# Layer 3 edge-row gather: two buffers of sixteen columns, with the previous batch's spill issued in the middle of a batch

A Trainium2 kernel in raw Bass, reviewed for correctness before it was run.

## The reference

~~~python
import numpy as np
import jax
import jax.numpy as jnp
def _softmax(x, axis=-1):
    return jax.nn.softmax(x, axis=axis)
def _gelu(x):
    return jax.nn.gelu(x, approximate=True)
def _silu(x):
    return jax.nn.silu(x)
def _sigmoid(x):
    return jax.nn.sigmoid(x)
def _layernorm(x, axis=-1, eps=1e-05):
    m = jnp.mean(x, axis=axis, keepdims=True)
    v = jnp.var(x, axis=axis, keepdims=True)
    return (x - m) / jnp.sqrt(v + eps)
def _scatter_add(tgt, idx, src, axis=0):
    return tgt.at[idx].add(src)
def _segment_sum(src, seg, n):
    return jax.ops.segment_sum(src, seg, n)
kernel_name = 'mk_gnn_preln_d4_gnn_r16_9c8155'
def setup_inputs(seed: int=0):
    np.random.seed(seed)
    _w = jnp.asarray
    def _rec_inputs():
        import jax
        import jax.numpy as jnp
        _gk = jax.random.key(seed)
        x = -0.0005121 + 1.001 * jax.random.normal(jax.random.fold_in(_gk, 1), (3125, 64), jnp.float32)
        src = jax.random.randint(jax.random.fold_in(_gk, 2), (100000,), 0, 3125, jnp.int32)
        dst = jax.random.randint(jax.random.fold_in(_gk, 3), (100000,), 0, 3125, jnp.int32)
        _o = jnp.argsort(dst, stable=True)
        src = src[_o]
        dst = dst[_o]
        edge_attr_64 = -8.16379e-05 + 0.999858 * jax.random.normal(jax.random.fold_in(_gk, 12), (100000, 64), jnp.float32)
        return (x, src, dst, edge_attr_64)
    x, src, dst, edge_attr_64 = _rec_inputs()
    def _L0_gnn_setup():
        import jax, jax.numpy as jnp
        import numpy as np
        NEG_SLOPE = 0.2
        def _gat_forward(atom_features, edges, W, a, merge_kernel):
            N = atom_features.shape[0]
            U = W.shape[-1]
            src, dst = (edges[:, 0], edges[:, 1])
            h = jnp.einsum('nf,hfu->nhu', atom_features, W)
            a_src = a[:, :U, 0]
            a_dst = a[:, U:, 0]
            alpha_src = jnp.einsum('nhu,hu->nh', h, a_src)
            alpha_dst = jnp.einsum('nhu,hu->nh', h, a_dst)
            scores = jax.nn.leaky_relu(alpha_src[src] + alpha_dst[dst], NEG_SLOPE)
            att = jnp.exp(jnp.clip(scores, -2.0, 2.0))
            att_sum = jax.ops.segment_sum(att, src, num_segments=N)
            att_norm = att / att_sum[src]
            msgs = h[dst] * att_norm[:, :, None]
            out = jax.ops.segment_sum(msgs, src, num_segments=N)
            merged = out.reshape(N, -1)
            return jax.nn.leaky_relu(merged @ merge_kernel, NEG_SLOPE)
        key = jax.random.key(seed)
        ks = jax.random.split(key, 6)
        N, E, F, U, H = (3125, 50000, 64, 64, 8)
        atom_features = jax.random.normal(ks[0], (N, F), dtype=jnp.float32)
        src = jnp.sort(jax.random.randint(ks[1], (E,), 0, N, dtype=jnp.int32))
        dst = jax.random.randint(ks[2], (E,), 0, N, dtype=jnp.int32)
        edges = jnp.stack([src, dst], axis=1)
        W = jax.random.normal(ks[3], (H, F, U), dtype=jnp.float32) * 0.1
        a = jax.random.normal(ks[4], (H, 2 * U, 1), dtype=jnp.float32) * 0.1
        merge_kernel = jax.random.normal(ks[5], (H * U, U), dtype=jnp.float32) * 0.05
        return {'atom_features': atom_features, 'edges': edges, 'W': W, 'a': a, 'merge_kernel': merge_kernel}
    _L0_gnn_all = _L0_gnn_setup()
    _L0_gnn_in = {k: v for k, v in _L0_gnn_all.items() if k in ('W', 'a', 'merge_kernel')}
    del _L0_gnn_all
    def _L1_gnn_setup():
        import jax, jax.numpy as jnp
        import numpy as np
        N_NODES = 6250
        N_EDGES = 78125
        D_IN = 64
        D_HID = 64
        D_OUT = 64
        def sage_conv(x, edge_index, w_l, b_l, w_r):
            src, dst = (edge_index[0], edge_index[1])
            n = x.shape[0]
            msg_sum = jax.ops.segment_sum(x[src], dst, num_segments=n)
            deg = jax.ops.segment_sum(jnp.ones((src.shape[0],), x.dtype), dst, num_segments=n)
            mean = msg_sum / jnp.maximum(deg, 1.0)[:, None]
            return mean @ w_l + b_l + x @ w_r
        key = jax.random.key(seed)
        ks = jax.random.split(key, 8)
        x = jax.random.normal(ks[0], (N_NODES, D_IN), dtype=jnp.float32)
        edge_index = jax.random.randint(ks[1], (2, N_EDGES), 0, N_NODES, dtype=jnp.int64)
        s1 = 1.0 / np.sqrt(D_IN)
        s2 = 1.0 / np.sqrt(D_HID)
        w1_l = jax.random.uniform(ks[2], (D_IN, D_HID), jnp.float32, -s1, s1)
        w1_r = jax.random.uniform(ks[3], (D_IN, D_HID), jnp.float32, -s1, s1)
        b1 = jax.random.uniform(ks[4], (D_HID,), jnp.float32, -s1, s1)
        w2_l = jax.random.uniform(ks[5], (D_HID, D_OUT), jnp.float32, -s2, s2)
        w2_r = jax.random.uniform(ks[6], (D_HID, D_OUT), jnp.float32, -s2, s2)
        b2 = jax.random.uniform(ks[7], (D_OUT,), jnp.float32, -s2, s2)
        return {'x': x, 'edge_index': edge_index, 'w1_l': w1_l, 'b1': b1, 'w1_r': w1_r, 'w2_l': w2_l, 'b2': b2, 'w2_r': w2_r}
    _L1_gnn_all = _L1_gnn_setup()
    _L1_gnn_in = {k: v for k, v in _L1_gnn_all.items() if k in ('w1_l', 'b1', 'w1_r', 'w2_l', 'b2', 'w2_r')}
    del _L1_gnn_all
    def _L2_gnn_setup():
        import jax, jax.numpy as jnp
        import numpy as np
        N_NODES = 6250
        N_EDGES = 100000
        D_IN = 64
        D_OUT = 64
        key = jax.random.key(seed)
        k_h, k_e, k_src, k_dst, k_w = jax.random.split(key, 5)
        h = jax.random.normal(k_h, (N_NODES, D_IN), dtype=jnp.float32)
        e = jax.random.normal(k_e, (N_EDGES, D_IN), dtype=jnp.float32)
        src = jax.random.randint(k_src, (N_EDGES,), 0, N_NODES, dtype=jnp.int32)
        dst = jax.random.randint(k_dst, (N_EDGES,), 0, N_NODES, dtype=jnp.int32)
        W = jax.random.normal(k_w, (D_OUT, 2 * D_IN), dtype=jnp.float32) * (1.0 / np.sqrt(2 * D_IN))
        b = jnp.zeros((D_OUT,), dtype=jnp.float32)
        return {'h': h, 'e': e, 'src': src, 'dst': dst, 'W': W, 'b': b}
    _L2_gnn_all = _L2_gnn_setup()
    _L2_gnn_in = {k: v for k, v in _L2_gnn_all.items() if k in ('W', 'b')}
    del _L2_gnn_all
    def _L3_gnn_setup():
        import jax, jax.numpy as jnp
        import numpy as np
        N, E, D, H = (3125, 31250, 64, 8)
        LN_EPS = 1e-05
        SM_EPS = 1e-16
        SLOPE = 0.2
        def layer_norm(x, g, b):
            mu = jnp.mean(x, axis=-1, keepdims=True)
            var = jnp.mean((x - mu) ** 2, axis=-1, keepdims=True)
            return (x - mu) * jax.lax.rsqrt(var + LN_EPS) * g + b
        key = jax.random.key(seed)
        ks = jax.random.split(key, 12)
        glorot = lambda k, shape: jax.random.normal(k, shape, jnp.float32) * np.sqrt(2.0 / (shape[0] + shape[-1]))
        return {'x': jax.random.normal(ks[0], (N, D), jnp.float32), 'edge_index': jax.random.randint(ks[1], (2, E), 0, N, jnp.int64), 'W_att': glorot(ks[2], (D, H * D)), 'att_src': glorot(ks[3], (H, D)), 'att_dst': glorot(ks[4], (H, D)), 'bias_att': jnp.zeros((D,), jnp.float32), 'W1': glorot(ks[5], (D, 2 * D)), 'b1': jnp.zeros((2 * D,), jnp.float32), 'W2': glorot(ks[6], (2 * D, D)), 'b2': jnp.zeros((D,), jnp.float32), 'ln1_g': jnp.ones((D,), jnp.float32), 'ln1_b': jnp.zeros((D,), jnp.float32), 'ln2_g': jnp.ones((D,), jnp.float32), 'ln2_b': jnp.zeros((D,), jnp.float32)}
    _L3_gnn_all = _L3_gnn_setup()
    _L3_gnn_in = {k: v for k, v in _L3_gnn_all.items() if k in ('W_att', 'att_src', 'att_dst', 'bias_att', 'W1', 'b1', 'W2', 'b2', 'ln1_g', 'ln1_b', 'ln2_g', 'ln2_b')}
    del _L3_gnn_all
    return {'x': x, 'src': src, 'dst': dst, 'edge_attr_64': edge_attr_64, 'L0_gnn_W': _L0_gnn_in['W'], 'L0_gnn_a': _L0_gnn_in['a'], 'L0_gnn_merge_kernel': _L0_gnn_in['merge_kernel'], 'L1_gnn_w1_l': _L1_gnn_in['w1_l'], 'L1_gnn_b1': _L1_gnn_in['b1'], 'L1_gnn_w1_r': _L1_gnn_in['w1_r'], 'L1_gnn_w2_l': _L1_gnn_in['w2_l'], 'L1_gnn_b2': _L1_gnn_in['b2'], 'L1_gnn_w2_r': _L1_gnn_in['w2_r'], 'L2_gnn_W': _L2_gnn_in['W'], 'L2_gnn_b': _L2_gnn_in['b'], 'L3_gnn_W_att': _L3_gnn_in['W_att'], 'L3_gnn_att_src': _L3_gnn_in['att_src'], 'L3_gnn_att_dst': _L3_gnn_in['att_dst'], 'L3_gnn_bias_att': _L3_gnn_in['bias_att'], 'L3_gnn_W1': _L3_gnn_in['W1'], 'L3_gnn_b1': _L3_gnn_in['b1'], 'L3_gnn_W2': _L3_gnn_in['W2'], 'L3_gnn_b2': _L3_gnn_in['b2'], 'L3_gnn_ln1_g': _L3_gnn_in['ln1_g'], 'L3_gnn_ln1_b': _L3_gnn_in['ln1_b'], 'L3_gnn_ln2_g': _L3_gnn_in['ln2_g'], 'L3_gnn_ln2_b': _L3_gnn_in['ln2_b']}
def reference(x, src, dst, edge_attr_64, L0_gnn_W, L0_gnn_a, L0_gnn_merge_kernel, L1_gnn_w1_l, L1_gnn_b1, L1_gnn_w1_r, L1_gnn_w2_l, L1_gnn_b2, L1_gnn_w2_r, L2_gnn_W, L2_gnn_b, L3_gnn_W_att, L3_gnn_att_src, L3_gnn_att_dst, L3_gnn_bias_att, L3_gnn_W1, L3_gnn_b1, L3_gnn_W2, L3_gnn_b2, L3_gnn_ln1_g, L3_gnn_ln1_b, L3_gnn_ln2_g, L3_gnn_ln2_b):
    import jax
    import jax.numpy as jnp
    def _L0_gnn_ref(atom_features, edges, W, a, merge_kernel):
        import jax, jax.numpy as jnp
        import numpy as np
        NEG_SLOPE = 0.2
        def _gat_forward(atom_features, edges, W, a, merge_kernel):
            N = atom_features.shape[0]
            U = W.shape[-1]
            src, dst = (edges[:, 0], edges[:, 1])
            h = jnp.einsum('nf,hfu->nhu', atom_features, W)
            a_src = a[:, :U, 0]
            a_dst = a[:, U:, 0]
            alpha_src = jnp.einsum('nhu,hu->nh', h, a_src)
            alpha_dst = jnp.einsum('nhu,hu->nh', h, a_dst)
            scores = jax.nn.leaky_relu(alpha_src[src] + alpha_dst[dst], NEG_SLOPE)
            att = jnp.exp(jnp.clip(scores, -2.0, 2.0))
            att_sum = jax.ops.segment_sum(att, src, num_segments=N)
            att_norm = att / att_sum[src]
            msgs = h[dst] * att_norm[:, :, None]
            out = jax.ops.segment_sum(msgs, src, num_segments=N)
            merged = out.reshape(N, -1)
            return jax.nn.leaky_relu(merged @ merge_kernel, NEG_SLOPE)
        return _gat_forward(atom_features, edges, W, a, merge_kernel)
    def _L1_gnn_ref(x, edge_index, w1_l, b1, w1_r, w2_l, b2, w2_r):
        import jax, jax.numpy as jnp
        import numpy as np
        N_NODES = 6250
        N_EDGES = 78125
        D_IN = 64
        D_HID = 64
        D_OUT = 64
        def sage_conv(x, edge_index, w_l, b_l, w_r):
            src, dst = (edge_index[0], edge_index[1])
            n = x.shape[0]
            msg_sum = jax.ops.segment_sum(x[src], dst, num_segments=n)
            deg = jax.ops.segment_sum(jnp.ones((src.shape[0],), x.dtype), dst, num_segments=n)
            mean = msg_sum / jnp.maximum(deg, 1.0)[:, None]
            return mean @ w_l + b_l + x @ w_r
        h = jax.nn.relu(sage_conv(x, edge_index, w1_l, b1, w1_r))
        return sage_conv(h, edge_index, w2_l, b2, w2_r)
    def _L2_gnn_ref(h, e, src, dst, W, b):
        import jax, jax.numpy as jnp
        import numpy as np
        N_NODES = 6250
        N_EDGES = 100000
        D_IN = 64
        D_OUT = 64
        n_nodes = h.shape[0]
        msg = h[src] * e
        summed = jax.ops.segment_sum(msg, dst, num_segments=n_nodes)
        cnt = jax.ops.segment_sum(jnp.ones((msg.shape[0],), msg.dtype), dst, num_segments=n_nodes)
        h_N = summed / jnp.maximum(cnt, 1.0)[:, None]
        h_total = jnp.concatenate([h, h_N], axis=1)
        return h_total @ W.T + b
    def _L3_gnn_ref(x, edge_index, W_att, att_src, att_dst, bias_att, W1, b1, W2, b2, ln1_g, ln1_b, ln2_g, ln2_b):
        import jax, jax.numpy as jnp
        import numpy as np
        N, E, D, H = (3125, 31250, 64, 8)
        LN_EPS = 1e-05
        SM_EPS = 1e-16
        SLOPE = 0.2
        def layer_norm(x, g, b):
            mu = jnp.mean(x, axis=-1, keepdims=True)
            var = jnp.mean((x - mu) ** 2, axis=-1, keepdims=True)
            return (x - mu) * jax.lax.rsqrt(var + LN_EPS) * g + b
        n = x.shape[0]
        h = (x @ W_att).reshape(n, H, D)
        a_src = jnp.einsum('nhc,hc->nh', h, att_src)
        a_dst = jnp.einsum('nhc,hc->nh', h, att_dst)
        loops = jnp.arange(n, dtype=edge_index.dtype)
        src = jnp.concatenate([edge_index[0], loops])
        dst = jnp.concatenate([edge_index[1], loops])
        e = a_src[src] + a_dst[dst]
        e = jnp.where(e > 0, e, SLOPE * e)
        m = jax.ops.segment_max(e, dst, num_segments=n)
        e = jnp.exp(e - m[dst])
        s = jax.ops.segment_sum(e, dst, num_segments=n)
        alpha = e / (s[dst] + SM_EPS)
        msg = alpha[:, :, None] * h[src]
        out = jax.ops.segment_sum(msg, dst, num_segments=n)
        att_out = out.mean(axis=1) + bias_att
        x1 = layer_norm(att_out + x, ln1_g, ln1_b)
        ff = jax.nn.relu(x1 @ W1 + b1) @ W2 + b2
        return layer_norm(ff + x1, ln2_g, ln2_b)
    edge_index = jnp.stack([src, dst])
    edge_index_t = jnp.stack([src, dst], axis=1)
    h = jnp.maximum(_layernorm(x, axis=-1), 0.0)
    x = x + _L0_gnn_ref(h, edge_index_t, L0_gnn_W, L0_gnn_a, L0_gnn_merge_kernel)
    h = jnp.maximum(_layernorm(x, axis=-1), 0.0)
    x = x + _L1_gnn_ref(h, edge_index, L1_gnn_w1_l, L1_gnn_b1, L1_gnn_w1_r, L1_gnn_w2_l, L1_gnn_b2, L1_gnn_w2_r)
    h = jnp.maximum(_layernorm(x, axis=-1), 0.0)
    x = x + _L2_gnn_ref(h, edge_attr_64, src, dst, L2_gnn_W, L2_gnn_b)
    h = jnp.maximum(_layernorm(x, axis=-1), 0.0)
    x = x + _L3_gnn_ref(h, edge_index, L3_gnn_W_att, L3_gnn_att_src, L3_gnn_att_dst, L3_gnn_bias_att, L3_gnn_W1, L3_gnn_b1, L3_gnn_W2, L3_gnn_b2, L3_gnn_ln1_g, L3_gnn_ln1_b, L3_gnn_ln2_g, L3_gnn_ln2_b)
    return x
_drawn_inputs = setup_inputs
def setup_inputs(seed=0):
    import zlib
    import numpy as np
    out = dict(_drawn_inputs(seed))
    spreads = {'L2_gnn_b': (0.0, 0.1),
     'L3_gnn_bias_att': (0.0, 0.1),
     'L3_gnn_b1': (0.0, 0.1),
     'L3_gnn_b2': (0.0, 0.1),
     'L3_gnn_ln1_g': (1.0, 0.2),
     'L3_gnn_ln1_b': (0.0, 0.1),
     'L3_gnn_ln2_g': (1.0, 0.2),
     'L3_gnn_ln2_b': (0.0, 0.1)}
    factors = {'L3_gnn_att_src': 8.0, 'L3_gnn_att_dst': 8.0}
    for name, (base, spread) in spreads.items():
        noise = np.random.default_rng([zlib.crc32(name.encode()), seed]).standard_normal(out[name].shape)
        drawn = base * np.exp(spread * noise) if base else spread * noise
        out[name] = jnp.asarray(drawn.astype(out[name].dtype))
    for name, factor in factors.items():
        out[name] = (out[name] * factor).astype(out[name].dtype)
    return out
~~~

## The kernel before

This version passed the check below.

Parts that the change does not touch are left out, as marked.

~~~python
from contextlib import ExitStack
import concourse.bass as bass
from concourse import mybir
from concourse.bass import OrderedEngineSet
F32 = mybir.dt.float32
BF16 = mybir.dt.bfloat16
F16 = mybir.dt.float16
I32 = mybir.dt.int32
ALU = mybir.AluOpType
ACT = mybir.ActivationFunctionType
AX = mybir.AxisListType
N, E, F, H = 3125, 100000, 64, 8
P = 125
W = N // P
T = 4
SLOTS = 4
U = 8
G = E // (P * T)
K = G + W - 1
Q = K // U
HF = H * F
D = 25
V = N // D
KV = G + V - 1
UV = 12
CW = 26 * D
HALF = (HF + H) // 2
R = F + H
C = E // P
FAR = 1.0e30
OUT = 1000.0
PARTS = 4
QP = Q // PARTS
GP = QP * U
CP = T * GP
TRAIL = 3
PAD = U
def load_group(nc, steps, k):
    _, values = nc.values_load_multi_w_load_instructions(
        steps.group[0:1, bass.ds(k, 1)], engines=[mybir.EngineType.SP], min_val=0, max_val=G - 1,
        skip_runtime_bounds_check_because="order_edges counts the groups, from 0 to G - 1")
    return values[0]
class Own:
    def __init__(self, eng, sem):
        self.eng, self.sem, self.n = eng, sem, 0
    def __call__(self, instruction):
        self.n += 1
        instruction.then_inc(self.sem, 1)
        self.eng.wait_ge(self.sem, self.n)
def rounds(nc, eng, step, load=None, steps=K, u=U):
    last = steps // u - 1
    def one_round(q):
        if load:
            values = load(q)
            for j in range(u):
                step(q, j, values[j])
        else:
            for j in range(u):
                step(q, j)
    one_round(0)
    with nc.Fori(1, last, 1, engines=OrderedEngineSet([eng.engine]), hint_back_edge=True) as q:
        one_round(q)
    one_round(last)
def load_windows(nc, engine, steps, first):
    _, values = nc.values_load_multi_w_load_instructions(
        steps.window[0:1, bass.ds(first + PAD, U)], engines=[engine], min_val=0, max_val=W - 1,
        skip_runtime_bounds_check_because="order_edges counts the windows, from 0 to W - 1")
    return values
def early(q, j, n=SLOTS):
    return isinstance(q, int) and q == 0 and j < n
def uses(q, j):
    return q * (U // SLOTS) + j // SLOTS
def after(q, j, n=1, count=Q):
    if isinstance(q, int) and q == count - 1 and j + n >= U:
        return None
    return (q, j + n) if j + n < U else (q + 1, j + n - U)
def before(q, j):
    if early(q, j, 1):
        return None
    return (q, j - 1) if j else (q - 1, U - 1)
def over(ap, shape):
    return ap.to_broadcast(list(shape))
class SharedSems:
    def __init__(self, nc, stack, n):
        self.nc, self.used = nc, 0
        self.all = [stack.enter_context(nc.semaphore(f"shared{i}")) for i in range(n)]
        assert [x.num for x in self.all] == list(range(self.all[0].num, self.all[0].num + n))
    def reset(self):
        if self.used:
            first = self.all[0].num
            self.nc.all_engine_barrier(sems_to_clear=range(first, first + self.used))
        self.used = 0
    def take(self):
        self.used += 1
        return self.all[self.used - 1]
class Scope:
# ... lines 97 to 100 left out
    def sb(self, name, shape, dt=F32):
        return self.stack.enter_context(self.nc.sbuf_tensor(f"{self.tag}_{name}", shape, dt))
    def ps(self, name, shape=(128, 512)):
        return self.stack.enter_context(self.nc.psum_tensor(f"{self.tag}_{name}", list(shape), F32))
# ... lines 105 to 108 left out
    def pool_dma_sems(self, name, n):
        return [self.stack.enter_context(self.nc.semaphore(f"{self.tag}_{name}{i}")) for i in range(n)]
class StepSems:
    NAMES = ("rel_ready", "hot_ready", "turned", "turned_copied", "near_ready", "z_ready", "leaky_ready", "less_max",
             "score_ready", "att_ready", "msg_ready", "sums_ready", "acc_ready", "zeroed", "gather_go", "load_go")
    def __init__(self, nc, stack):
        self.nc, self.base, self.used = nc, 0, False
        self.gathered = [stack.enter_context(nc.semaphore(f"step_gathered{i}")) for i in range(4)]
        self.keys_in = [stack.enter_context(nc.semaphore(f"step_keys_in{i}")) for i in range(4)]
        self.streamed = [stack.enter_context(nc.semaphore(f"step_streamed{i}")) for i in range(4)]
        self.by_name = {n: stack.enter_context(nc.semaphore(f"step_{n}")) for n in self.NAMES}
# ... lines 120 to 161 left out
def set_up(nc, m, io):
    with ExitStack() as stack:
        s = Scope(nc, stack, "setup", m.shared)
        loaded, made, iota_made = s.sem("loaded"), s.sem("made"), s.sem("iota_made")
        ints = s.sb("ints", [P, P], I32)
        step_ints = s.sb("step_ints", [128, CW], I32)
        group_ints = s.sb("group_ints", [100, 2], I32)
        block = stack.enter_context(nc.Block())
        @block.sync
        def _(sp):
            loads = [
# ... lines 173 to 179 left out
                (m.ff1[:, :], io["ff1"]), (m.ff1_b[:, :], io["ff1_b"]), (m.ff2[:, :], io["ff2"]),
                (m.rows[:, :], io["rows"].rearrange("a n -> (a n)").partition_broadcast(P)),
            ]
            for out, in_ in loads:
                sp.dma_start(out, in_, allow_slow_non_contiguous=in_.shape[0] == 100).then_inc(loaded, 16)
            sp.wait_ge(loaded, 16 * len(loads))
        @block.gpsimd
        def _(pool):
            own = Own(pool, made)
            g = nc.gpsimd
            own(g.memset(m.ident[:, :], 0.0))
            own(g.affine_select(out=m.ident[:, :], in_=m.ident[:, :], compare_op=ALU.not_equal, fill=1.0,
# ... lines 192 to 206 left out
def plan_steps(nc, own, s, m, steps=K):
    v = nc.vector
    own(v.tensor_tensor(s.finish[:, :], s.last_window[:, :], m.group_iota[:, :], ALU.add))
    for j in range(2):
        own(v.tensor_scalar(s.done[:, j, 0:steps], m.step_iota[0:100, 0:steps], s.finish[:, j:j + 1], None, ALU.is_gt))
def order_edges(nc, m):
    with ExitStack() as stack:
        s = Scope(nc, stack, "order", m.shared)
        s.finish = s.sb("finish", [100, 2])
        s.done = s.sb("done", [100, 2, KV])
        s.last_window = s.sb("last_window", [100, 2])
# ... lines 218 to 235 left out
        ps = s.ps("sums")
        ps2 = s.ps("before")
        block = stack.enter_context(nc.Block())
        def finish_steps(dve, own, table, n):
            v = nc.vector
# ... lines 241 to 247 left out
        def finish_fine(dve, own, n):
# ... lines 249 to 252 left out
            own(v.tensor_copy(t.group[:, :], t.group_f[0:1, :]))
            own(v.tensor_scalar(t.first[:, :], t.window_f[:, :], float(D), None, ALU.mult))
            own(v.tensor_scalar(t.last[:, :], t.window_f[:, :], float(D), float(D - 1), ALU.mult, ALU.add))
            own(v.memset(t.same[:, 0:1], 0.0))
# ... lines 257 to 336 left out
def scatter_and_tables(nc, m):
    with ExitStack() as stack:
        s = Scope(nc, stack, "l0tab", m.shared)
        slot_place = [s.sb(f"place{i}", [P, 8], I32) for i in range(2)]
        slot_record = [s.sb(f"record{i}", [P, 8, 2], I32) for i in range(2)]
        staged, sent, go = s.sem("staged"), s.pool_dma_sems("sent", 2), s.sem("go")
        tables = Tables(nc, s, m)
        count = Count(nc, s, m)
        block = stack.enter_context(nc.Block())
        @block.gpsimd
        def _(pool):
            def half(i, b):
# ... lines 349 to 351 left out
                nc.gpsimd.tensor_copy(slot_record[b][:, :, :],
                                      m.record[:, bass.ds(16 * i + 8 * b, 8), :]).then_inc(staged, 1)
                pool.wait_ge(staged, 2 * i + b + 1)
                pool.sem_inc(go, 1)
                for t in range(8):
# ... lines 357 to 367 left out
class Count:
# ... lines 369 to 385 left out
    def sp(self, sp):
        nc, m = self.nc, self.m
        def store(q, j, v):
            sp.wait_ge(self.sum_ready, UV * q + j + 1)
            sp.sem_inc(self.go, 1)
            sp.dma_start(m.counts[bass.ds(v, 1), :, :].rearrange("v i c -> i (v c)"),
                         self.sum[j % SLOTS][:, :, :].rearrange("p a c -> p (a c)")).then_inc(self.sum_out[j % SLOTS], 16)
        def step(q, j, values):
            k = UV * q + j
# ... lines 395 to 420 left out
    def dve(self, dve):
        nc, m, v = self.nc, self.m, self.nc.vector
        def add(q, j):
            k, b = UV * q + j, j % 2
            dve.wait_ge(self.count_ready, k + 1)
            if early(q, j, 1):
                v.tensor_copy(self.sum[0][:, :, :], self.ps[0][0:P, :, 0:CW // 2]).then_inc(self.sum_ready, 1)
                return
            dve.wait_ge(self.sum_ready, k)
# ... lines 430 to 434 left out
        def step(q, j):
# ... lines 436 to 438 left out
            v.tensor_scalar(self.held[b][:, :], codes[:, :, 2], m.fine.first[0:P, bass.ds(k, 1)],
                            m.fine.last[0:P, bass.ds(k, 1)], ALU.max, ALU.min).then_inc(self.held_ready, 1)
            if not early(q, j, 2):
                dve.wait_ge(self.count_ready, k - 1)
# ... lines 443 to 484 left out
class Tables:
# ... lines 486 to 499 left out
    def write(self, block, x, wt, at, table_score, count=None):
# ... lines 501 to 553 left out
        def _(sp):
# ... lines 555 to 558 left out
            if count:
                count.sp(sp)
def attend(nc, m, tag, steps, from_spill, part=0):
    q0, count = (QP * part, QP) if from_spill else (0, Q)
    near_cols = 2 * H if from_spill else H
    with ExitStack() as stack:
# ... lines 565 to 588 left out
        def _(sp):
            def load(q, j):
# ... lines 591 to 600 left out
                if from_spill:
                    sp.dma_start(pairs[j % SLOTS][:, 0:T],
                                 m.dst[bass.ds(g * (P * T), P * T)].rearrange("(p t) -> p t", t=T)).then_inc(keys_in[j % SLOTS], 16)
                    sp.dma_start(rows[j % SLOTS][:, :, :],
                                 m.spill[bass.ds(g * (P * T), P * T), :].rearrange("(p t) c -> p t c", t=T)
# ... lines 606 to 614 left out
        def _(pool):
            if part == 0:
                nc.gpsimd.memset(m.acc[:, :, :], 0.0).then_inc(zeroed, 1)
            if gather_next:
                gather_next.pool(pool)
            if from_spill:
                return
            def gather(q, j):
# ... lines 623 to 627 left out
                for t in range(T):
                    pool.indirect_dma_start(
                        rows[j % SLOTS][:, t, :], None, m.table[:, :],
                        bass.IndirectOffsetOnAxis(ap=pairs[j % SLOTS][:, 2 * t + 1:2 * t + 2], axis=0)).then_inc(rows_in[j % SLOTS], 16)
            rounds(nc, pool, gather)
        @block.vector
        def _(dve):
            v = nc.vector
            def one_hot(q, j):
# ... lines 637 to 643 left out
                v.tensor_tensor(hot[j % SLOTS][:, :, :], over(rel[j % SLOTS][:, :].unsqueeze(2), (P, T, P)),
                                over(m.node_iota[:, :].unsqueeze(1), (P, T, P)), ALU.is_equal).then_inc(hot_ready, 1)
            def scores(q, j):
                k, b = U * q + j, j % 2
                dve.wait_ge(near_ready, k + 1)
                dve.wait_ge(rows_in[j % SLOTS], base + rows_count * (uses(q, j) + 1))
                near = near_ps[b][0:P, 0:T * near_cols].rearrange("p (t c) -> p t c", t=T)
                v.tensor_tensor(z[b][:, :, :], near[:, :, 0:H], rows[j % SLOTS][:, :, F:R], ALU.add).then_inc(z_ready, 1)
                dve.wait_ge(z_ready, k + 1)
                v.scalar_tensor_tensor(z[b][:, :, :], z[b][:, :, :], 0.2, z[b][:, :, :], ALU.mult,
# ... lines 654 to 754 left out
def gather_sum(nc, m, tag, cols, edge_attr=None):
    with ExitStack() as stack:
# ... lines 757 to 774 left out
        def _(sp):
            def load(q, j):
                k = U * q + j
                g = load_group(nc, steps, k)
                if not early(q, j):
# ... lines 780 to 785 left out
                    sp.sem_inc(load_go, 1)
                here = bass.ds(g * (P * T), P * T)
                sp.dma_start(sources[j % SLOTS][:, :], m.src[here].rearrange("(p t) -> p t", t=T)).then_inc(keys_in[j % SLOTS], 16)
                sp.dma_start(keys[j % SLOTS][:, :], m.dst[here].rearrange("(p t) -> p t", t=T)).then_inc(keys_in[j % SLOTS], 16)
# ... lines 790 to 792 left out
            rounds(nc, sp, load)
        @block.gpsimd
        def _(pool):
            nc.gpsimd.memset(m.acc[:, :, 0:cols], 0.0).then_inc(zeroed, 1)
            def gather(q, j):
                k = U * q + j
# ... lines 799 to 802 left out
                for t in range(T):
                    pool.indirect_dma_start(rows[j % SLOTS][:, t, :], None, m.table[:, :],
                                            bass.IndirectOffsetOnAxis(ap=sources[j % SLOTS][:, t:t + 1], axis=0)
                                            ).then_inc(rows_in[j % SLOTS], 16)
            rounds(nc, pool, gather)
        @block.vector
        def _(dve):
            v = nc.vector
            def accumulate(q, j, w):
                k, b = U * q + j, j % 2
                dve.wait_ge(sums_ready, k + 1)
                if not early(q, j, 1):
                    dve.wait_ge(acc_ready, k)
                v.tensor_tensor(m.acc[:, bass.ds(w, 1), 0:cols], m.acc[:, bass.ds(w, 1), 0:cols],
                                sum_ps[b][0:P, 0:cols].unsqueeze(1), ALU.add).then_inc(acc_ready, 1)
            def step(q, j, window_before):
                k = U * q + j
                dve.wait_ge(keys_in[j % SLOTS], loads * (uses(q, j) + 1))
                if not early(q, j):
                    dve.wait_ge(sums_ready, k - 3)
                v.tensor_scalar(rel[j % SLOTS][:, :], keys[j % SLOTS][:, :], steps.first_node[0:P, bass.ds(k, 1)], None,
                                ALU.subtract).then_inc(rel_ready, 1)
                dve.wait_ge(rel_ready, k + 1)
                v.tensor_tensor(hot[j % SLOTS][:, :, :], over(rel[j % SLOTS][:, :].unsqueeze(2), (P, T, P)),
                                over(m.node_iota[:, :].unsqueeze(1), (P, T, P)), ALU.is_equal).then_inc(hot_ready, 1)
                if edge_attr is not None:
                    dve.wait_ge(rows_in[j % SLOTS], base + 16 * T * (uses(q, j) + 1))
                    v.tensor_tensor(msg[j % SLOTS][:, :, :], rows[j % SLOTS][:, :, 0:F], attr[j % SLOTS][:, :, :], ALU.mult).then_inc(msg_ready, 1)
                if before(q, j):
                    accumulate(*before(q, j), window_before)
            dve.wait_ge(zeroed, 1)
            rounds(nc, dve, step, lambda q: load_windows(nc, mybir.EngineType.DVE, steps, U * q - 1))
# ... lines 835 to 851 left out
AT_ONCE = 3
def count_sum(nc, m, tag):
    chunks = [(w, min(AT_ONCE, W - w)) for w in range(0, W, AT_ONCE)]
    with ExitStack() as stack:
        s = Scope(nc, stack, tag, m.shared)
        h_one = s.sb("h_one", [P, W, F + 1])
# ... lines 858 to 862 left out
        h_ready, sums_ready, sums_copied, turned, done = (
            s.sem(n) for n in ("h_ready", "sums_ready", "sums_copied", "turned", "done"))
        block = stack.enter_context(nc.Block())
        @block.sync
        def _(sp):
# ... lines 868 to 982 left out
def finish_layer0(nc, m):
    with ExitStack() as stack:
        s = Scope(nc, stack, "l0end", m.shared)
        norm_scratch(s)
# ... lines 987 to 993 left out
        rows_ready, written = s.sem("rows_ready"), s.sem("written")
        block = stack.enter_context(nc.Block())
        @block.vector
        def _(dve):
# ... lines 998 to 1036 left out
def finish_mean(nc, m, tag, weight, bias, kind):
    with ExitStack() as stack:
        s = Scope(nc, stack, tag, m.shared)
        norm_scratch(s)
# ... lines 1041 to 1045 left out
        own_sem, rows_ready, written = s.sem("dve_step"), s.sem("rows_ready"), s.sem("written")
        block = stack.enter_context(nc.Block())
        @block.vector
        def _(dve):
            own, v = Own(dve, own_sem), nc.vector
            if kind == "hidden":
                own(v.tensor_copy(m.degree[:, :], m.acc[:, :, F]))
            own(v.tensor_scalar(inv[:, :], m.degree[:, :], 1.0, None, ALU.max))
            own(v.reciprocal(inv[:, :], inv[:, :]))
            own(v.tensor_tensor(cat[:, :, 0:F], m.acc[:, :, 0:F], over(inv[:, :].unsqueeze(2), (P, W, F)), ALU.mult))
            v.tensor_copy(cat[:, :, F:2 * F], m.h[:, :, :]).then_inc(dense.ready, 1)
            dve.wait_ge(dense.out_ready, 1)
            for w0, n, out in dense.banks():
                b = over(bias.unsqueeze(1), (P, n, F))
                if kind == "hidden":
                    own(v.tensor_tensor(m.h[:, w0:w0 + n, :], out, b, ALU.add))
                else:
                    own(v.tensor_tensor(cat[:, w0:w0 + n, 0:F], out, b, ALU.add))
                    own(v.tensor_tensor(m.x[:, w0:w0 + n, :], m.x[:, w0:w0 + n, :], cat[:, w0:w0 + n, 0:F], ALU.add))
            if kind == "hidden":
                own(v.tensor_scalar(m.h[:, :, :], m.h[:, :, :], 0.0, None, ALU.max))
            if kind == "last":
                layer_norm(nc, own, s, m.x[:, :, :], m.h[:, :, :])
            v.memset(inv[:, :], 0.0).then_inc(rows_ready, 1)
        @block.tensor
        def _(pe):
            dense.pe_turn(pe, cat, 2 * F)
            dense.pe_out(pe, 2 * F, weight)
        @block.scalar
        def _(act):
            dense.act(act, 2 * F)
            if kind == "last":
                norm_root(nc, act, s, 1)
        if kind != "edges":
            @block.sync
            def _(sp):
                sp.wait_ge(rows_ready, 1)
                sp.dma_start(m.table[:, 0:F].rearrange("(w p) c -> p w c", p=P), m.h[:, :, :]).then_inc(written, 16)
                sp.wait_ge(written, 16)
def tables3(nc, m):
    with ExitStack() as stack:
        s = Scope(nc, stack, "l3tab", m.shared)
        tables = Tables(nc, s, m)
        block = stack.enter_context(nc.Block())
        tables.write(block, m.x, m.wt3, m.at3, table_score=0)
def part_edges(part):
    return part * GP * P * T, T * (min(G, GP * (part + 1)) - GP * part)
class GatherRows:
    def __init__(self, nc, s, m, part):
        self.nc, self.m = nc, m
        self.first, self.columns = part_edges(part)
        self.index = [s.sb(f"next_index{i}", [P, 8], I32) for i in range(4)]
        self.rows = [s.sb(f"next_rows{i}", [P, 8, R]) for i in range(4)]
        self.staged, self.kept, self.go = s.sem("staged"), s.sem("kept"), s.sem("go")
        self.runs_in = s.sem("runs_in")
        self.before = sum(part_edges(i)[1] // 32 for i in range(part))
    def sp(self, sp):
        m, n = self.m, self.columns
        for run, source in ((m.src_part, m.src), (m.dst_part, m.dst)):
            sp.dma_start(run[:, 0:n], source[self.first:self.first + P * n].rearrange("(p c) -> p c", p=P)
                         ).then_inc(self.runs_in, 16)
    def pool(self, pool):
        nc, m, n = self.nc, self.m, self.columns
        spill = m.spill[self.first:self.first + P * n, :].rearrange("(p c) r -> p c r", p=P)
        def finish(i, b):
            pool.wait_ge(m.gathered[b], 128 * (i + self.before + 1))
            nc.gpsimd.tensor_copy(m.edge_score[:, bass.ds(32 * i + 8 * b, 8), :],
                                  self.rows[b][:, :, F:R]).then_inc(self.kept, 1)
            pool.sem_inc(self.go, 1)
            pool.dma_start(spill[:, bass.ds(32 * i + 8 * b, 8), :], self.rows[b][:, :, :]).then_inc(m.spilled[b], 16)
        def batch(i, b):
            first = isinstance(i, int) and i == 0
            if not first:
                pool.wait_ge(m.spilled[b], 16 * (i + self.before))
                pool.wait_ge(self.kept, 4 * i + b - 3)
            nc.gpsimd.tensor_copy(self.index[b][:, :], m.src_part[:, bass.ds(32 * i + 8 * b, 8)]).then_inc(self.staged, 1)
            pool.wait_ge(self.staged, 4 * i + b + 1)
            pool.sem_inc(self.go, 1)
            for t in range(8):
                pool.indirect_dma_start(self.rows[b][:, t, :], None, m.table[:, :],
                                        bass.IndirectOffsetOnAxis(ap=self.index[b][:, t:t + 1], axis=0)
                                        ).then_inc(m.gathered[b], 16)
            if b:
                finish(i, b - 1)
            elif not first:
                finish(i - 1, 3)
        pool.wait_ge(self.runs_in, 32)
        for b in range(4):
            batch(0, b)
        with pool.Fori(1, n // 32, 1) as i:
            for b in range(4):
                batch(i, b)
        finish(n // 32 - 1, 3)
        for b in range(4):
            pool.wait_ge(m.spilled[b], 16 * (n // 32 + self.before))
        pool.wait_ge(self.kept, n // 8)
def gather_rows3(nc, m):
    with ExitStack() as stack:
        s = Scope(nc, stack, "l3rows", m.shared)
        gather = GatherRows(nc, s, m, 0)
        block = stack.enter_context(nc.Block())
        @block.sync
        def _(sp):
            gather.sp(sp)
        @block.gpsimd
        def _(pool):
            gather.pool(pool)
def maxima3(nc, m, part):
    first_edge, C = part_edges(part)
    with ExitStack() as stack:
        s = Scope(nc, stack, f"l3max{part}", m.shared)
        key, neq, same0 = s.sb("key", [P, C]), s.sb("neq", [P, C]), s.sb("same0", [P, C])
        run = s.sb("run", [P, C, H])
        ends = s.sb("ends", [P, 4])
        edge_turn = s.sb("edge_turn", [4, 128])
        prev_last = s.sb("prev_last", [P, 1])
        cont, whole = s.sb("cont", [P, 1]), s.sb("whole", [P, 1])
        pack = s.sb("pack", [P, 4, H])
        turned = s.sb("turned", [H, 4, 128])
        carry = s.sb("carry", [H, 128])
        carry_in = s.sb("carry_in", [H, 128])
        carry_p = s.sb("carry_p", [P, H])
        last_f, low = s.sb("last_f", [P, W]), s.sb("low", [P, W])
        factor = s.sb("factor", [P, W, H])
        drop_ready, factor_ready = s.sem("drop_ready"), s.sem("factor_ready")
        cum = s.sb("cum", [P, W])
        last_i = s.sb("last_i", [P, W], I32)
        found = s.sb("found", [P, W, H])
        hole = s.sb("hole", [P, W])
        rest = s.sb("rest", [P, W, H])
        s.rest = rest[:, :, :]
        ps = s.ps("sums")
        ps2 = s.ps("before")
        ps3 = [s.ps(f"turn{i}") for i in range(4)]
        own_sem = s.sem("dve_step")
        to_pe, from_pe = s.sem("operands_ready"), s.sem("products_ready")
        run_ready, run_written, found_in, index_ready = s.sem("run_ready"), s.sem("run_written"), m.found_in, s.sem("index_ready")
        block = stack.enter_context(nc.Block())
        @block.vector
        def _(dve):
            own, v = Own(dve, own_sem), nc.vector
            v.tensor_copy(key[:, :], m.dst_part[:, 0:C]).then_inc(to_pe, 1)
            dve.wait_ge(from_pe, 1)
            if part == 0:
                own(v.tensor_tensor_scan(cum[:, :], m.ones[0:P, 0:W], ps[0:P, 0:W], 0.0, ALU.mult, ALU.add))
                own(v.tensor_tensor(cum[:, :], cum[:, :], ps[0:P, 0:W], ALU.subtract))
# ... lines 1192 to 1205 left out
            for h in range(H):
                own(v.tensor_tensor_scan(run[:, :, h], neq[:, :], m.edge_score[:, 0:C, h], -FAR, ALU.add, ALU.max))
            own(v.tensor_copy(pack[:, 0, :], run[:, C - 1, :]))
            own(v.tensor_copy(pack[:, 1, :], over(key[:, 0:1], (P, H))))
            v.tensor_copy(pack[:, 2, :], over(key[:, C - 1:C], (P, H))).then_inc(to_pe, 1)
            dve.wait_ge(from_pe, 2)
            for i in range(3):
                own(v.tensor_copy(turned[:, i, 0:P], ps3[i][0:H, 0:P]))
            last, first, final = turned[:, 0, 0:P], turned[:, 1, 0:P], turned[:, 2, 0:P]
            gate = turned[:, 3, 0:P]
            own(v.memset(carry_in[:, :], -FAR))
            own(v.memset(gate, -FAR))
            own(v.tensor_tensor(turned[:, 3, 1:P], turned[:, 1, 1:P], turned[:, 2, 0:P - 1], ALU.not_equal))
            own(v.tensor_scalar(turned[:, 3, 1:P], turned[:, 3, 1:P], -FAR, None, ALU.mult))
            own(v.tensor_tensor(final, first, final, ALU.not_equal))
            own(v.scalar_tensor_tensor(final, final, -FAR, gate, ALU.mult, ALU.min))
            own(v.tensor_tensor_scan(carry[:, 0:P], final, last, -FAR, ALU.add, ALU.max))
# ... lines 1223 to 1233 left out
            own(v.tensor_scalar(hole[:, :], hole[:, :], -FAR, None, ALU.mult))
            dve.wait_ge(found_in, 16 * W * (part + 1))
            own(v.tensor_tensor(found[:, :, :], found[:, :, :], over(hole[:, :].unsqueeze(2), (P, W, H)), ALU.add))
            own(v.tensor_tensor(found[:, :, :], found[:, :, :], m.near[:, :, :], ALU.add))
# ... lines 1238 to 1242 left out
            split3(nc, own, s, found[:, :, :], [m.near_parts[:, :, i, H:2 * H] for i in range(3)])
            if part:
                dve.wait_ge(factor_ready, 1)
                v.tensor_tensor(m.acc[:, :, 0:HF].rearrange("p w (h f) -> p w h f", h=H),
                                m.acc[:, :, 0:HF].rearrange("p w (h f) -> p w h f", h=H),
                                over(factor[:, :, :].unsqueeze(3), (P, W, H, F)), ALU.mult)
                own(v.tensor_tensor(m.acc[:, :, HF:HF + H], m.acc[:, :, HF:HF + H], factor[:, :, :], ALU.mult))
            if part == PARTS - 1:
                own(v.tensor_tensor(m.loop_att[:, :, :], m.loop_att[:, :, :], m.maximum[:, :, :], ALU.subtract))
        if part:
            @block.scalar
            def _(act):
# ... lines 1255 to 1268 left out
        def _(sp):
            sp.wait_ge(run_ready, 1)
            sp.dma_start(m.running[0:P * C, :].rearrange("(p c) h -> p c h", p=P), run[:, :, :]).then_inc(run_written, 16)
        @block.gpsimd
        def _(pool):
            pool.wait_ge(index_ready, 1)
            pool.wait_ge(run_written, 16)
            for w in range(W):
                pool.indirect_dma_start(found[:, w, :], None, m.running[:, :],
                                        bass.IndirectOffsetOnAxis(ap=last_i[:, w:w + 1], axis=0)).then_inc(found_in, 16)
            pool.wait_ge(found_in, 16 * W * (part + 1))
def finish_layer3(nc, m, io, out):
    with ExitStack() as stack:
        s = Scope(nc, stack, "l3end", m.shared)
        norm_scratch(s)
# ... lines 1284 to 1291 left out
        ff_out, result_ready, written = s.sem("ff_out"), s.sem("result_ready"), s.sem("written")
        block = stack.enter_context(nc.Block())
        bias_att, b2, g1, c1, g2, c2 = (m.rows[:, i * F:(i + 1) * F] for i in range(3, 9))
        chunks = (W + 3) // 4
        def rowwise(ap, n=W):
# ... lines 1297 to 1364 left out
LAYERS = 4
def program(nc, io, out):
    m = Memory()
    with ExitStack() as stack:
        def sb(name, shape, dt=F32):
            return stack.enter_context(nc.sbuf_tensor(name, shape, dt))
        m.x, m.h = sb("x", [P, W, F]), sb("h", [P, W, F])
        m.h_turned = sb("h_turned", [F, N])
        m.src_run, m.dst_run = sb("src_run", [P, C], I32), sb("dst_run", [P, C], I32)
        m.last_key = sb("last_key", [100, 2], I32)
        m.wt0, m.at0, m.merge = sb("wt0", [F, HF]), sb("at0", [F, 2 * H]), sb("merge", [F, H, F])
        m.wt3, m.at3, m.value3 = sb("wt3", [F, HF]), sb("at3", [F, 2 * H]), sb("value3", [2 * F, 4, F])
        m.sage1, m.sage2, m.edge_w = (sb(n, [2 * F, F]) for n in ("sage1", "sage2", "edge_w"))
        m.ff1, m.ff1_b, m.ff2 = sb("ff1", [F, 2 * F]), sb("ff1_b", [2 * F, 1]), sb("ff2", [2 * F, F])
        m.rows = sb("rows", [P, 9 * F])
        m.ident, m.ones, m.upto = (sb(n, [128, 128]) for n in ("ident", "ones", "upto"))
        m.node_iota, m.step_iota = sb("node_iota", [P, P]), sb("step_iota", [128, KV])
        m.code_iota = sb("code_iota", [P, CW], F16)
        m.group_iota, m.edge_iota = sb("group_iota", [100, 2]), sb("edge_iota", [100, 2])
        for name in ("by_dst", "by_src"):
            t = Memory()
            t.group_f, t.window_f, t.first_node = (sb(f"{name}_{n}", [128, K]) for n in ("group_f", "window_f", "first"))
            t.group, t.window = sb(f"{name}_group", [1, K], I32), sb(f"{name}_window", [1, K + 2 * PAD], I32)
            if name == "by_dst":
                m.by_dst = t
            else:
                m.by_src = t
        m.fine = Memory()
        m.fine.group_f, m.fine.window_f, m.fine.first, m.fine.last, m.fine.same = (
            sb(f"fine_{n}", [128, KV]) for n in ("group_f", "window_f", "first", "last", "same"))
        m.fine.group, m.fine.place = sb("fine_group", [1, KV], I32), sb("fine_place", [1, KV + TRAIL], I32)
        m.near, m.far = sb("near", [P, W, H]), sb("far", [P, W, H])
        m.near_parts = sb("near_parts", [P, W, 3, 2 * H], BF16)
        m.degree, m.loop_att = sb("degree", [P, W]), sb("loop_att", [P, W, H])
        m.src, m.dst = io["src"], io["dst"]
        m.records = nc.dram_tensor("records", (E, 2), I32, kind="Internal").ap()
        m.codes = nc.dram_tensor("codes", (E, 3), F32, kind="Internal").ap()
        m.counts = nc.dram_tensor("counts", (V + SLOTS, P, CW), F32, kind="Internal").ap()
        m.table = nc.dram_tensor("table", (N, R), F32, kind="Internal").ap()
        m.spill = nc.dram_tensor("spill", (E, R), F32, kind="Internal").ap()
        m.running = nc.dram_tensor("running", (P * CP, H), F32, kind="Internal").ap()
        m.sems, m.shared = StepSems(nc, stack), SharedSems(nc, stack, 48)
        set_up(nc, m, io)
        with ExitStack() as early:
            m.place = early.enter_context(nc.sbuf_tensor("place", [P, C], I32))
            m.record = early.enter_context(nc.sbuf_tensor("record", [P, C, 2], I32))
            order_edges(nc, m)
            scatter_and_tables(nc, m)
        with ExitStack() as rest:
            m.acc = rest.enter_context(nc.sbuf_tensor("acc", [P, W, HF + H], F32))
            attend(nc, m, "l0", m.by_src, from_spill=False)
            finish_layer0(nc, m)
            if LAYERS >= 2:
                count_sum(nc, m, "l1a")
                finish_mean(nc, m, "l1a_end", m.sage1[:, :], m.rows[:, 0:F], "hidden")
                count_sum(nc, m, "l1b")
                finish_mean(nc, m, "l1b_end", m.sage2[:, :], m.rows[:, F:2 * F], "last")
            if LAYERS >= 3:
                gather_sum(nc, m, "l2", F, io["edge_attr"])
                finish_mean(nc, m, "l2_end", m.edge_w[:, :], m.rows[:, 2 * F:3 * F], "edges")
            if LAYERS >= 4:
                tables3(nc, m)
                with ExitStack() as scores:
                    def part_sb(name, shape, dt=F32):
                        return scores.enter_context(nc.sbuf_tensor(name, shape, dt))
                    m.edge_score = part_sb("edge_score", [P, CP, H])
                    m.src_part, m.dst_part = part_sb("src_part", [P, CP], I32), part_sb("dst_part", [P, CP], I32)
                    m.last_edge, m.maximum = part_sb("last_edge", [P, W]), part_sb("maximum", [P, W, H])
                    m.gathered = [scores.enter_context(nc.semaphore(f"l3_gathered{i}")) for i in range(4)]
                    m.spilled = [scores.enter_context(nc.semaphore(f"l3_spilled{i}")) for i in range(4)]
                    m.found_in = scores.enter_context(nc.semaphore("l3_found_in"))
                    gather_rows3(nc, m)
                    for part in range(PARTS):
                        maxima3(nc, m, part)
                        attend(nc, m, f"l3_{part}", m.by_dst, from_spill=True, part=part)
                finish_layer3(nc, m, io, out)
            else:
                with ExitStack() as st:
                    w = st.enter_context(nc.semaphore("dbg"))
                    block = st.enter_context(nc.Block())
                    @block.sync
                    def _(sp):
                        sp.dma_start(out.rearrange("(w p) f -> p w f", p=P), m.x[:, :, :]).then_inc(w, 16)
                        sp.wait_ge(w, 16)
def kernel(**inputs):
    import numpy as np
    import concourse.bacc as bacc
    from concourse.bass_utils import run_bass_kernel_spmd
    a = {k: np.asarray(v) for k, v in inputs.items()}
    a0, w0 = a["L0_gnn_a"], a["L0_gnn_W"]
    w3 = a["L3_gnn_W_att"]
    arrays = {
        "x": a["x"], "src": a["src"], "dst": a["dst"], "edge_attr": a["edge_attr_64"],
        "wt0": w0.transpose(2, 0, 1).reshape(F, HF),
        "at0": np.concatenate([a0[:, :F, 0].T, a0[:, F:, 0].T], axis=1),
        "merge": a["L0_gnn_merge_kernel"].reshape(H, F, F).transpose(1, 0, 2),
        "wt3": w3.reshape(F, H, F).transpose(2, 1, 0).reshape(F, HF),
        "at3": np.concatenate([a["L3_gnn_att_src"].T, a["L3_gnn_att_dst"].T], axis=1),
        "value3": w3.reshape(F, 4, 2, F).transpose(2, 0, 1, 3).reshape(2 * F, 4, F),
        "sage1": np.concatenate([a["L1_gnn_w1_l"], a["L1_gnn_w1_r"]]),
        "sage2": np.concatenate([a["L1_gnn_w2_l"], a["L1_gnn_w2_r"]]),
        "edge_w": np.concatenate([a["L2_gnn_W"].T[F:], a["L2_gnn_W"].T[:F]]),
        "ff1": a["L3_gnn_W1"], "ff1_b": a["L3_gnn_b1"].reshape(2 * F, 1), "ff2": a["L3_gnn_W2"],
        "rows": np.stack([a[n] for n in (
            "L1_gnn_b1", "L1_gnn_b2", "L2_gnn_b", "L3_gnn_bias_att", "L3_gnn_b2",
            "L3_gnn_ln1_g", "L3_gnn_ln1_b", "L3_gnn_ln2_g", "L3_gnn_ln2_b")]),
    }
    nc = bacc.Bacc("TRN2", target_bir_lowering=False, num_devices=1)
    io = {}
    for name, value in arrays.items():
        arrays[name] = np.ascontiguousarray(value)
        io[name] = nc.dram_tensor(name + "_in", value.shape, mybir.dt.from_np(value.dtype), kind="ExternalInput").ap()
    out = nc.dram_tensor("out", (N, F), F32, kind="ExternalOutput").ap()
    program(nc, io, out)
    r = run_bass_kernel_spmd(nc, [{k + "_in": v for k, v in arrays.items()}], core_ids=[0])
    return r.results[0]["out"]
~~~

## The change

`GatherRows` fetches each edge's source row from `m.table`, keeps the eight score columns in `m.edge_score`, and writes the whole rows to `m.spill` for the attention pass. The change replaces four buffers of eight columns by two buffers of `BATCH` = 16 columns, so that there are half as many index copies, score copies, spill DMAs and waits, and each spill is twice as long. The previous batch is finished after half of the current batch's gathers have been issued, so the DMA queue still holds work on both sides of that wait. SBUF use stays the same, and four semaphores are no longer needed.

~~~diff
--- before.py
+++ after.py
@@ -32,8 +32,9 @@
 PARTS = 4
 QP = Q // PARTS
 GP = QP * U
 CP = T * GP
+BATCH = 16
 TRAIL = 3
 PAD = U
 def load_group(nc, steps, k):
     _, values = nc.values_load_multi_w_load_instructions(
@@ -1093,13 +1094,13 @@
 class GatherRows:
     def __init__(self, nc, s, m, part):
         self.nc, self.m = nc, m
         self.first, self.columns = part_edges(part)
-        self.index = [s.sb(f"next_index{i}", [P, 8], I32) for i in range(4)]
-        self.rows = [s.sb(f"next_rows{i}", [P, 8, R]) for i in range(4)]
+        self.index = [s.sb(f"next_index{i}", [P, BATCH], I32) for i in range(2)]
+        self.rows = [s.sb(f"next_rows{i}", [P, BATCH, R]) for i in range(2)]
         self.staged, self.kept, self.go = s.sem("staged"), s.sem("kept"), s.sem("go")
         self.runs_in = s.sem("runs_in")
-        self.before = sum(part_edges(i)[1] // 32 for i in range(part))
+        self.before = sum(part_edges(i)[1] // (2 * BATCH) for i in range(part))
     def sp(self, sp):
         m, n = self.m, self.columns
         for run, source in ((m.src_part, m.src), (m.dst_part, m.dst)):
             sp.dma_start(run[:, 0:n], source[self.first:self.first + P * n].rearrange("(p c) -> p c", p=P)
@@ -1107,39 +1108,42 @@
     def pool(self, pool):
         nc, m, n = self.nc, self.m, self.columns
         spill = m.spill[self.first:self.first + P * n, :].rearrange("(p c) r -> p c r", p=P)
         def finish(i, b):
-            pool.wait_ge(m.gathered[b], 128 * (i + self.before + 1))
-            nc.gpsimd.tensor_copy(m.edge_score[:, bass.ds(32 * i + 8 * b, 8), :],
+            pool.wait_ge(m.gathered[b], 16 * BATCH * (i + self.before + 1))
+            nc.gpsimd.tensor_copy(m.edge_score[:, bass.ds(BATCH * (2 * i + b), BATCH), :],
                                   self.rows[b][:, :, F:R]).then_inc(self.kept, 1)
             pool.sem_inc(self.go, 1)
-            pool.dma_start(spill[:, bass.ds(32 * i + 8 * b, 8), :], self.rows[b][:, :, :]).then_inc(m.spilled[b], 16)
+            pool.dma_start(spill[:, bass.ds(BATCH * (2 * i + b), BATCH), :], self.rows[b][:, :, :]
+                           ).then_inc(m.spilled[b], 16)
         def batch(i, b):
             first = isinstance(i, int) and i == 0
             if not first:
                 pool.wait_ge(m.spilled[b], 16 * (i + self.before))
-                pool.wait_ge(self.kept, 4 * i + b - 3)
-            nc.gpsimd.tensor_copy(self.index[b][:, :], m.src_part[:, bass.ds(32 * i + 8 * b, 8)]).then_inc(self.staged, 1)
-            pool.wait_ge(self.staged, 4 * i + b + 1)
+                pool.wait_ge(self.kept, 2 * i + b - 1)
+            nc.gpsimd.tensor_copy(self.index[b][:, :],
+                                  m.src_part[:, bass.ds(BATCH * (2 * i + b), BATCH)]).then_inc(self.staged, 1)
+            pool.wait_ge(self.staged, 2 * i + b + 1)
             pool.sem_inc(self.go, 1)
-            for t in range(8):
+            for t in range(BATCH):
+                if t == BATCH // 2:
+                    if b:
+                        finish(i, 0)
+                    elif not first:
+                        finish(i - 1, 1)
                 pool.indirect_dma_start(self.rows[b][:, t, :], None, m.table[:, :],
                                         bass.IndirectOffsetOnAxis(ap=self.index[b][:, t:t + 1], axis=0)
                                         ).then_inc(m.gathered[b], 16)
-            if b:
-                finish(i, b - 1)
-            elif not first:
-                finish(i - 1, 3)
         pool.wait_ge(self.runs_in, 32)
-        for b in range(4):
+        for b in range(2):
             batch(0, b)
-        with pool.Fori(1, n // 32, 1) as i:
-            for b in range(4):
+        with pool.Fori(1, n // (2 * BATCH), 1) as i:
+            for b in range(2):
                 batch(i, b)
-        finish(n // 32 - 1, 3)
-        for b in range(4):
-            pool.wait_ge(m.spilled[b], 16 * (n // 32 + self.before))
-        pool.wait_ge(self.kept, n // 8)
+        finish(n // (2 * BATCH) - 1, 1)
+        for b in range(2):
+            pool.wait_ge(m.spilled[b], 16 * (n // (2 * BATCH) + self.before))
+        pool.wait_ge(self.kept, n // BATCH)
 def gather_rows3(nc, m):
     with ExitStack() as stack:
         s = Scope(nc, stack, "l3rows", m.shared)
         gather = GatherRows(nc, s, m, 0)
@@ -1429,10 +1433,10 @@
                         return scores.enter_context(nc.sbuf_tensor(name, shape, dt))
                     m.edge_score = part_sb("edge_score", [P, CP, H])
                     m.src_part, m.dst_part = part_sb("src_part", [P, CP], I32), part_sb("dst_part", [P, CP], I32)
                     m.last_edge, m.maximum = part_sb("last_edge", [P, W]), part_sb("maximum", [P, W, H])
-                    m.gathered = [scores.enter_context(nc.semaphore(f"l3_gathered{i}")) for i in range(4)]
-                    m.spilled = [scores.enter_context(nc.semaphore(f"l3_spilled{i}")) for i in range(4)]
+                    m.gathered = [scores.enter_context(nc.semaphore(f"l3_gathered{i}")) for i in range(2)]
+                    m.spilled = [scores.enter_context(nc.semaphore(f"l3_spilled{i}")) for i in range(2)]
                     m.found_in = scores.enter_context(nc.semaphore("l3_found_in"))
                     gather_rows3(nc, m)
                     for part in range(PARTS):
                         maxima3(nc, m, part)
~~~

## The check

The check is the build for the chip, then a run in the instruction-level simulator with its race detector on. The run must end, and the outputs must be finite and agree with the reference within bounds. The ways it can end:

A. it passes
B. a data race: two accesses to the same memory (SBUF, PSUM or DRAM) that nothing orders, a PSUM bank conflict among them
C. a semaphore race: a wait that different increments can meet, or an increment or clear that is not ordered with a wait and can change what the wait sees
D. deadlock or hang: instructions wait on each other for ever, whether the build finds the cycle, the simulator stops, or the run times out
E. NaN or inf turns up in an output or on the way
F. wrong values: finite, but they differ from the reference by more than the check allows
G. a read of memory that was never written or still holds another tile's data, or an access out of bounds
H. the build refuses the kernel: no space, an operand or instruction that the hardware rules do not allow, or a check of the builder such as low-precision accumulation
I. the chip stops the program with an error

## The review, before the run

**Trip counts.** `part_edges` gives 224 columns for parts 0 to 2 and 4·(200−168) = 128 for part 3. One trip still covers `2 * BATCH` = 32 columns, so there are 7, 7, 7 and 4 trips with no remainder. `self.before` is 0, 7, 14 and 21.

**`m.gathered[b]`.** It is never cleared between parts. Each trip adds 16 gathers × 16 = 256, and `finish` waits for `16 * BATCH * (i + self.before + 1)`. `finish(i, 0)` runs inside `batch(i, 1)`, when all of `batch(i, 0)` has been issued and nothing of `batch(i + 1, 0)` has. `finish(i - 1, 1)` runs inside `batch(i, 0)`, before `batch(i, 1)`. Only the full count of issued gathers meets either wait, which is the condition in the Trainium skill's "DMA: Bandwidth & Descriptors". The final value is 25·256 = 6400. The step semaphores in `gather_sum` carry a `base` plus 64 per use over 56 uses, so values in the thousands already occur.

**`rows[b]` reuse.** `batch(i, b)` overwrites rows that the copy and spill of trip i−1 read.
- Spill: the wait is `16 * (i + self.before)`, exactly the spills through trip i−1. For b = 1 that spill is issued in the middle of `batch(i, 0)`, ahead of the wait, so it can be met.
- Score copy: `kept >= 2 * i + b - 1`. `finish(i-1, 0)` is finish number 2i−1 and `finish(i-1, 1)` is number 2i. Both match.
- The mid-batch `finish` touches only the other buffer, so the gathers on either side of it do not conflict with it.

**`index[b]` reuse.** The copy for trip i follows a `finish(i-1, b)` that waited for every gather using the old indices. The new gathers wait for `staged >= 2 * i + b + 1`, the ordinal of this copy. The second eight gathers follow the same wait in Pool program order.

**First and last trips.** `batch(0, 0)` calls no finish; `batch(0, 1)` calls `finish(0, 0)` at t = 8. `batch(last, 1)` finishes buffer 0, and the tail call finishes buffer 1. The closing waits are 16·(trips + before) per spill semaphore and `n // BATCH` = 14 or 8 copies, equal to 2·trips. No wait precedes its producer in Pool order, so there is no deadlock.

**Bounds and coverage.** The largest offset is 16·(2·6+1) = 208, plus 16 is 224 = `CP`; in part 3 it is 112 + 16 = 128. The smallest in the loop is `finish(i - 1, 1)` at i = 1, column 16. Starts 16·(2i+b) cover every column once. Products of compound loop expressions were already used, as in `128 * (i + self.before + 1)`.

**Space and operands.** Rows take 2·16·72·4 = 9216 bytes per partition, as 4·8·72·4 did; indices stay at 128 bytes. The copies keep their form with 16 instead of 8. Each spill row becomes 4608 contiguous bytes.

**Semaphore allocation.** The lists of two take positions that the old lists of four and four already covered. `SharedSems` is allocated earlier, so its consecutive-number assertion is unaffected. Visible uses of `m.gathered` and `m.spilled` have b in 0 and 1.

**DMA depth.** Up to 16 + 8 = 24 gathers can be outstanding at the mid-batch wait, against 16 before. At 125 rows each that is 3000 row descriptors over the engines. The Trainium skill's "Debugging Trainium Hangs" names the Pool carveout of 16 KiB per partition as a limit. At 16 bytes per descriptor that is about 1024 per partition. Even a five-way split of 125 rows gives about 24·26 = 624 on one engine, so this fits.

**Numerics.** The same bytes move to the same places; no arithmetic changes.

**Least trusted place.** The mid-batch `finish` in `batch`, because it mixes two buffers' semaphores and raises the DMA depth. Its counts close at every trip.

Chances: A 91%, B 2%, C 2%, D 2%, E 0.5%, F 0.5%, G 0.5%, H 1%, I 0.5%.
Forecast: A.

## The result

The version passed the check.

## Which parts matter

Each of these was run through the same check:

- the change without its part at lines 1111 to 1115 (from `pool.wait_ge(m.gathered[b], 128 * (i + self.before + 1))`) of the kernel before: was refused by the build ("AssertionError: tensor_copy free size mismatch: AP[0] has 64 elements per partition, AP[1] has 128 elements per partition /   line 1155, in _: gather.pool(pool) /   line 1137, in pool: batch(0, b)")
- the change without its part at lines 1120 to 1124 (from `pool.wait_ge(self.kept, 4 * i + b - 3)`) of the kernel before: was refused by the build ("AssertionError: tensor_copy free size mismatch: AP[0] has 16 elements per partition, AP[1] has 8 elements per partition /   line 1148, in gather_rows3: @block.gpsimd /   line 1150, in _: gather.pool(pool)")
- the change without its part at lines 1128 to 1141 (from `if b:`) of the kernel before: was refused by the build ("IndexError: list index out of range /   line 1158, in gather_rows3: @block.gpsimd /   line 1160, in _: gather.pool(pool)")

## Why

The change rests on numbers in `GatherRows`, which must all fit two buffers of 16 columns, and on the place of each `finish`. The check passed, and the lines show why.

**Gather to finish.** `pool.wait_ge(m.gathered[b], 16 * BATCH * (i + self.before + 1))` asks for 256 per trip, and a trip raises `m.gathered[b]` by 16 gathers times 16. When `finish(i, 0)` runs in `batch(i, 1)`, `batch(i, 0)` is fully issued and `batch(i + 1, 0)` has not begun. `finish(i - 1, 1)` in `batch(i, 0)` stands the same way before `batch(i, 1)`. The wait is met only when every gather of that buffer has landed. Had the middle of `batch(i, b)` finished its own buffer, only eight of its sixteen gathers would precede the wait in Pool order. The other eight would stand behind it, so Pool would wait for itself (not run).

**Reuse of `rows[b]`.** Two waits guard it: `pool.wait_ge(m.spilled[b], 16 * (i + self.before))` and `pool.wait_ge(self.kept, 2 * i + b - 1)`. Before `batch(i, 0)` the last copy issued is `finish(i - 1, 0)`, number 2i−1. Before `batch(i, 1)` it is `finish(i - 1, 1)`, number 2i. The formula gives exactly these. One more would hang for b = 0: the wait stands at the head of `batch(i, 0)`, and copy 2i is issued later in the same batch, at t = 8. One less would leave the copy out of `rows[b]` without its own wait (neither was run).

**Reuse of `index[b]`.** No wait names this buffer at the copy. It is ordered by `finish(i - 1, b)`, which precedes `batch(i, b)` in Pool order and has waited for all gathers that read the old indices. The new gathers follow `pool.wait_ge(self.staged, 2 * i + b + 1)`, the number of this copy.

**Values carried over the parts.** `m.gathered` and `m.spilled` outlive a part, so `self.before` must count the trips of the earlier parts. It divides by `2 * BATCH` = 32, as before, giving 0, 7, 14 and 21. With `BATCH` as the divisor the later parts would wait for counts never reached (not run). The closing `pool.wait_ge(self.kept, n // BATCH)` asks for 14 or 8 copies, two per trip.

**Columns.** `BATCH * (2 * i + b)` covers 224 or 128 columns without overlap. The row buffers still take 9216 bytes per partition.

**What the left-out runs decide.** Each of the three was refused by the build. Keeping the old `finish` gave "AP[0] has 64 elements per partition, AP[1] has 128 elements per partition", which is eight columns against sixteen. Keeping the old index copy gave 16 against 8. Keeping the old `finish` calls at the end of a batch, the old loops over four buffers and the old tail gave "list index out of range", since the lists now hold two. These runs show that the parts depend on one another in shape and list length. None reached the simulator, so they say nothing of the thresholds or of the place of the `finish`.

Not settled: whether the `kept` wait is needed beside the others, how deep the descriptor queue gets, and whether the version is faster.

## On a chip

At the mid-batch wait up to 24 gathers can be outstanding instead of 16, and the Trainium skill's "Debugging Trainium Hangs" names too many descriptors for the Pool queue's SBUF carveout as a cause of hangs. Nothing shown says whether the simulator models that limit, so a run on a chip would have to confirm the depth.

## The review in hindsight

The forecast was right. The deciding step was placing each `finish` in Pool order against the batches around it: "Only the full count of issued gathers meets either wait". Matching `kept` to copy ordinals ("finish number 2i−1", "number 2i") then closed the race between the score copy and the next gathers, and a hang at that wait.

The review also found the order that no line names at the copy, that of `index[b]`, in the earlier `finish(i-1, b)`.

One step is weaker than it reads. "so this fits" rests on an assumed split of 125 rows over five engines and on the assumption that one engine may use the 1024 descriptors that one partition holds, and it leaves out the spill DMAs. The passing simulator run does not confirm that figure. It should have been marked as an open point for the chip.

## What to carry to other kernels

When the number of buffers and the length of a batch change together, work out again every threshold that counts batches: per-buffer totals, shared ordinals, the offset carried between calls, and the closing waits. When a wait moves into the middle of an issue loop, check that everything it waits for from its own engine is issued before it in that engine's order, and, where DMAs raise the semaphore, that no newer increment of that semaphore is. The builds that refused a half-made change here show that shapes and list lengths must agree; the counts still have to be traced by hand.
